# Whitening output pass unrolled over a ring of nineteen buffers with early loads, plus a new gate on the second half of each gather

A Trainium2 kernel in raw Bass, reviewed for correctness before it was run.

## The reference

~~~python
import numpy as np
import jax
import jax.numpy as jnp
def _softmax(x, axis=-1):
    return jax.nn.softmax(x, axis=axis)
def _gelu(x):
    return jax.nn.gelu(x, approximate=True)
def _silu(x):
    return jax.nn.silu(x)
def _sigmoid(x):
    return jax.nn.sigmoid(x)
def _layernorm(x, axis=-1, eps=1e-5):
    m = jnp.mean(x, axis=axis, keepdims=True)
    v = jnp.var(x, axis=axis, keepdims=True)
    return (x - m) / jnp.sqrt(v + eps)
def _scatter_add(tgt, idx, src, axis=0):
    return tgt.at[idx].add(src)
def _segment_sum(src, seg, n):
    return jax.ops.segment_sum(src, seg, n)
kernel_name = 'mk_conv_preact_d2_conv_nchw256_b7780a'
def setup_inputs(seed: int = 0):
    np.random.seed(seed)
    _w = jnp.asarray
    def _rec_inputs():
        import jax
        import jax.numpy as jnp
        _gk = jax.random.key(seed)
        x = -0.000125 + 0.9999 * jax.random.normal(jax.random.fold_in(_gk, 1), (8, 256, 128, 128), jnp.float32)
        return x
    x = _rec_inputs()
    def _L0_conv_setup():
        import jax, jax.numpy as jnp
        import numpy as np
        FEAT, HEADS, GROUPS = (256, 8, 4)
        HD = FEAT // HEADS
        def conv2d(x, w, b, pad):
            y = jax.lax.conv_general_dilated(x, w, (1, 1), [(pad, pad), (pad, pad)], dimension_numbers=('NCHW', 'OIHW', 'NCHW'))
            return y + b[None, :, None, None]
        def _sample_one(img, grid):
            C, H, W = img.shape
            ix = ((grid[..., 0] + 1.0) * W - 1.0) * 0.5
            iy = ((grid[..., 1] + 1.0) * H - 1.0) * 0.5
            x0 = jnp.floor(ix)
            y0 = jnp.floor(iy)
            x1 = x0 + 1.0
            y1 = y0 + 1.0
            w00 = (x1 - ix) * (y1 - iy)
            w01 = (ix - x0) * (y1 - iy)
            w10 = (x1 - ix) * (iy - y0)
            w11 = (ix - x0) * (iy - y0)
            def g(xq, yq, w):
                valid = (xq >= 0) & (xq <= W - 1) & (yq >= 0) & (yq <= H - 1)
                xc = jnp.clip(xq, 0, W - 1).astype(jnp.int32)
                yc = jnp.clip(yq, 0, H - 1).astype(jnp.int32)
                return img[:, yc, xc] * (w * valid)[None]
            return g(x0, y0, w00) + g(x1, y0, w01) + g(x0, y1, w10) + g(x1, y1, w11)
        _sample = jax.vmap(jax.vmap(_sample_one))
        key = jax.random.key(seed)
        ks = jax.random.split(key, 8)
        B, C, H, W = (8, FEAT, 128, 128)
        x = jax.random.normal(ks[0], (B, C, H, W), jnp.float32)
        offset_w = 0.01 * jax.random.normal(ks[1], (2 * GROUPS, C, 3, 3), jnp.float32)
        offset_b = jnp.zeros((2 * GROUPS,), jnp.float32)
        mod_w = 0.01 * jax.random.normal(ks[2], (GROUPS, C, 3, 3), jnp.float32)
        mod_b = jnp.ones((GROUPS,), jnp.float32)
        kv_w = 0.02 * jax.random.normal(ks[3], (2 * C, C, 1, 1), jnp.float32)
        kv_b = jnp.zeros((2 * C,), jnp.float32)
        out_w = 0.02 * jax.random.normal(ks[4], (C, C, 1, 1), jnp.float32)
        out_b = jnp.zeros((C,), jnp.float32)
        return dict(x=x, offset_w=offset_w, offset_b=offset_b, mod_w=mod_w, mod_b=mod_b, kv_w=kv_w, kv_b=kv_b, out_w=out_w, out_b=out_b)
    _L0_conv_all = _L0_conv_setup()
    _L0_conv_in = {k: v for k, v in _L0_conv_all.items() if k in ('offset_w', 'offset_b', 'mod_w', 'mod_b', 'kv_w', 'kv_b', 'out_w', 'out_b', )}
    del _L0_conv_all
    def _L1_conv_setup():
        import jax, jax.numpy as jnp
        import numpy as np
        EPS = 0.0001
        def _zca_forward(x, weight, bias, groups=16):
            N, C, H, W = x.shape
            G = groups
            c = C // G
            M = N * H * W
            xf = jnp.transpose(x, (1, 0, 2, 3)).reshape(C, M)
            mu = jnp.mean(xf, axis=1, keepdims=True)
            xc = xf - mu
            xg = xc.reshape(G, c, M)
            cov = jnp.einsum('gim,gjm->gij', xg, xg) / M
            cov = cov + EPS * jnp.eye(c, dtype=x.dtype)
            e, v = jnp.linalg.eigh(cov)
            inv_sqrt = jax.lax.rsqrt(e)
            proj = jnp.einsum('gik,gk,gjk->gij', v, inv_sqrt, v)
            xw = jnp.einsum('gij,gjm->gim', proj, xg).reshape(C, M)
            out = xw * weight + bias
            return jnp.transpose(out.reshape(C, N, H, W), (1, 0, 2, 3))
        key = jax.random.key(seed)
        k1, k2 = jax.random.split(key)
        N, C, H, W = (64, 256, 56, 56)
        x = jax.random.normal(k1, (N, C, H, W), dtype=jnp.float32)
        weight = jax.random.uniform(k2, (C, 1), dtype=jnp.float32)
        bias = jnp.zeros((C, 1), dtype=jnp.float32)
        return {'x': x, 'weight': weight, 'bias': bias}
    _L1_conv_all = _L1_conv_setup()
    _L1_conv_in = {k: v for k, v in _L1_conv_all.items() if k in ('weight', 'bias', )}
    del _L1_conv_all
    return {
        "x": x,
        "L0_conv_offset_w": _L0_conv_in["offset_w"],
        "L0_conv_offset_b": _L0_conv_in["offset_b"],
        "L0_conv_mod_w": _L0_conv_in["mod_w"],
        "L0_conv_mod_b": _L0_conv_in["mod_b"],
        "L0_conv_kv_w": _L0_conv_in["kv_w"],
        "L0_conv_kv_b": _L0_conv_in["kv_b"],
        "L0_conv_out_w": _L0_conv_in["out_w"],
        "L0_conv_out_b": _L0_conv_in["out_b"],
        "L1_conv_weight": _L1_conv_in["weight"],
        "L1_conv_bias": _L1_conv_in["bias"],
    }
def reference(x, L0_conv_offset_w, L0_conv_offset_b, L0_conv_mod_w, L0_conv_mod_b, L0_conv_kv_w, L0_conv_kv_b, L0_conv_out_w, L0_conv_out_b, L1_conv_weight, L1_conv_bias):
    import jax
    import jax.numpy as jnp
    def _L0_conv_ref(x, offset_w, offset_b, mod_w, mod_b, kv_w, kv_b, out_w, out_b):
        import jax, jax.numpy as jnp
        import numpy as np
        FEAT, HEADS, GROUPS = (256, 8, 4)
        HD = FEAT // HEADS
        def conv2d(x, w, b, pad):
            y = jax.lax.conv_general_dilated(x, w, (1, 1), [(pad, pad), (pad, pad)], dimension_numbers=('NCHW', 'OIHW', 'NCHW'))
            return y + b[None, :, None, None]
        def _sample_one(img, grid):
            C, H, W = img.shape
            ix = ((grid[..., 0] + 1.0) * W - 1.0) * 0.5
            iy = ((grid[..., 1] + 1.0) * H - 1.0) * 0.5
            x0 = jnp.floor(ix)
            y0 = jnp.floor(iy)
            x1 = x0 + 1.0
            y1 = y0 + 1.0
            w00 = (x1 - ix) * (y1 - iy)
            w01 = (ix - x0) * (y1 - iy)
            w10 = (x1 - ix) * (iy - y0)
            w11 = (ix - x0) * (iy - y0)
            def g(xq, yq, w):
                valid = (xq >= 0) & (xq <= W - 1) & (yq >= 0) & (yq <= H - 1)
                xc = jnp.clip(xq, 0, W - 1).astype(jnp.int32)
                yc = jnp.clip(yq, 0, H - 1).astype(jnp.int32)
                return img[:, yc, xc] * (w * valid)[None]
            return g(x0, y0, w00) + g(x1, y0, w01) + g(x0, y1, w10) + g(x1, y1, w11)
        _sample = jax.vmap(jax.vmap(_sample_one))
        B, C, H, W = x.shape
        offsets = conv2d(x, offset_w, offset_b, 1)
        mod = 1.0 + jnp.tanh(conv2d(x, mod_w, mod_b, 1))
        kv = conv2d(x, kv_w, kv_b, 0)
        v = kv[:, C:].reshape(B, HEADS, HD, H, W)
        g_idx = jnp.arange(HEADS) % GROUPS
        off = offsets.reshape(B, GROUPS, 2, H, W)[:, g_idx]
        xx = jnp.arange(W, dtype=x.dtype)[None, :]
        yy = jnp.arange(H, dtype=x.dtype)[:, None]
        px = xx + off[:, :, 0]
        py = yy + off[:, :, 1]
        gx = 2.0 * px / (W - 1) - 1.0
        gy = 2.0 * py / (H - 1) - 1.0
        grid = jnp.stack([gx, gy], axis=-1)
        sampled = _sample(v, grid) * mod[:, g_idx][:, :, None]
        out = sampled.reshape(B, C, H, W)
        return conv2d(out, out_w, out_b, 0)
    def _L1_conv_ref(x, weight, bias):
        import jax, jax.numpy as jnp
        import numpy as np
        EPS = 0.0001
        def _zca_forward(x, weight, bias, groups=16):
            N, C, H, W = x.shape
            G = groups
            c = C // G
            M = N * H * W
            xf = jnp.transpose(x, (1, 0, 2, 3)).reshape(C, M)
            mu = jnp.mean(xf, axis=1, keepdims=True)
            xc = xf - mu
            xg = xc.reshape(G, c, M)
            cov = jnp.einsum('gim,gjm->gij', xg, xg) / M
            cov = cov + EPS * jnp.eye(c, dtype=x.dtype)
            e, v = jnp.linalg.eigh(cov)
            inv_sqrt = jax.lax.rsqrt(e)
            proj = jnp.einsum('gik,gk,gjk->gij', v, inv_sqrt, v)
            xw = jnp.einsum('gij,gjm->gim', proj, xg).reshape(C, M)
            out = xw * weight + bias
            return jnp.transpose(out.reshape(C, N, H, W), (1, 0, 2, 3))
        return _zca_forward(x, weight, bias)
    def _gn(v, G=32, eps=1e-5):
        B_, C_, H_, W_ = v.shape
        g = v.reshape(B_, G, C_ // G, H_, W_)
        m = jnp.mean(g, axis=(2, 3, 4), keepdims=True)
        s = jnp.var(g, axis=(2, 3, 4), keepdims=True)
        return ((g - m) / jnp.sqrt(s + eps)).reshape(v.shape)
    def _ln_c(v, eps=1e-6):
        m = jnp.mean(v, axis=1, keepdims=True)
        s = jnp.var(v, axis=1, keepdims=True)
        return (v - m) / jnp.sqrt(s + eps)
    def _ln_t(v, eps=1e-5):
        m = jnp.mean(v, axis=-1, keepdims=True)
        s = jnp.var(v, axis=-1, keepdims=True)
        return (v - m) / jnp.sqrt(s + eps)
    def _to_tokens(v):
        B_, C_, H_, W_ = v.shape
        return v.reshape(B_, C_, H_ * W_).transpose(0, 2, 1)
    def _from_tokens(t, like):
        B_, C_, H_, W_ = like.shape
        return t.transpose(0, 2, 1).reshape(B_, C_, H_, W_)
    x = x + _L0_conv_ref(_gn(x), L0_conv_offset_w, L0_conv_offset_b, L0_conv_mod_w, L0_conv_mod_b, L0_conv_kv_w, L0_conv_kv_b, L0_conv_out_w, L0_conv_out_b)
    x = x + _L1_conv_ref(_gn(x), L1_conv_weight, L1_conv_bias)
    return x
_drawn_inputs = setup_inputs
def setup_inputs(seed=0):
    import zlib
    import numpy as np
    out = dict(_drawn_inputs(seed))
    spreads = {'L0_conv_offset_b': (0.0, 0.368),
     'L0_conv_mod_b': (1.0, 0.6),
     'L0_conv_kv_b': (0.0, 0.1),
     'L0_conv_out_b': (0.0, 0.1),
     'L1_conv_bias': (0.0, 0.1)}
    factors = {'L0_conv_mod_w': 3.19}
    for name, (base, spread) in spreads.items():
        noise = np.random.default_rng([zlib.crc32(name.encode()), seed]).standard_normal(out[name].shape)
        drawn = base * np.exp(spread * noise) if base else spread * noise
        out[name] = jnp.asarray(drawn.astype(out[name].dtype))
    for name, factor in factors.items():
        out[name] = (out[name] * factor).astype(out[name].dtype)
    return out
~~~

## The kernel before

This version passed the check below.

Parts that the change does not touch are left out, as marked.

~~~python
from contextlib import ExitStack
import concourse.bass as bass
from concourse import mybir
ALU = mybir.AluOpType
ACT = mybir.ActivationFunctionType
AX_X = mybir.AxisListType.X
F32 = mybir.dt.float32
U32 = mybir.dt.uint32
P = 128
C, H, W = 256, 128, 128
PIX = H * W
CC = C // P
G = 4
CG = C // G
NTAP = 9
NO = 3 * G
NT = NTAP * NO
NA = C + NT
ROWS = 4
BP = ROWS * W
BLOCKS = H // ROWS
PAIRS = BLOCKS // 2
NJ = ROWS * G
PATCH = 4 * CG
ENT = 2 * CG
VROWS = H
VROW = G * W * ENT
IMG = VROWS * VROW
QR = 2 * ROWS
NQ = H // QR
NH = NJ // 2
RING = 4
SHORT = 2
SAMP_FREE = 4
GRAM_FULL = 3
Y_FREE = 3
HELD = 12
EARLY = 7
AGAIN = tuple(range(HELD, PAIRS))
YB = 4 * BP
NY = CC * PIX // YB
GN1 = 8
GZ = 16
EPS_GN, EPS_Z = 1e-5, 1e-4
MAGIC = 12582912.0
def newton_factors():
    low, factors = (EPS_Z / (4 * GZ)) ** 0.5, []
    while low < 1 - 1e-9:
        f = min(2.6, 3 / (1 + low + low * low)) ** 0.5
        factors.append(f)
        low = min(f * r * (3 - (f * r) ** 2) / 2 for r in (low, 1.0))
    return factors
FACTORS = newton_factors()
def deform_zca_kernel(nc, B, x, wA, biasA, bias_off, wO, bias_o, w_z, bias_z, out):
    v2 = [nc.dram_tensor(f"v2_{j}", [IMG], F32, kind="Internal").ap() for j in range(2)]
    x1 = nc.dram_tensor("x1", [B, CC, P, PIX], F32, kind="Internal").ap()
    x_v = x.rearrange("b (c p) h w -> b p c (h w)", p=P)
    out_v = out.rearrange("b (c p) h w -> b p c (h w)", p=P)
    x1_v = x1.rearrange("b c p n -> b p c n")
    v2_flat = [v.rearrange("(a n) -> a n", a=1) for v in v2]
    v2_rows = [v.rearrange("(r x e) -> x r e", x=W, e=ENT) for v in v2]
    ctx = ExitStack()
    with ctx:
        def sb(name, shape, dt=F32):
            return ctx.enter_context(nc.sbuf_tensor(name, shape, dt))
        def ps(name):
            return ctx.enter_context(nc.psum_tensor(name, [P, 512], F32))
        def sem(name):
            return ctx.enter_context(nc.semaphore(name))
# ... lines 70 to 156 left out
        xr_ld = [sem(f"xr_ld{m}") for m in range(2)]
        x1_st = [sem(f"x1_st{m}") for m in range(2)]
        psG_full = [sem(f"psG_full{j}") for j in range(2)]
        psG_free = sem("psG_free")
        wh_v = sem("wh_v")
        wh_p = sem("wh_p")
        wh_a = sem("wh_a")
        ns_t = sem("ns_t")
        ns_zy = sem("ns_zy")
        ns_zt = sem("ns_zt")
        ns_new = sem("ns_new")
        map_v = sem("map_v")
        piece_ld = [sem(f"piece_ld{j}") for j in range(NY)]
        y_mm = sem("y_mm")
        y_add = sem("y_add")
        y_st = [sem(f"y_st{j}") for j in range(NY)]
        small = tsum[:, :, :].rearrange("p r n -> p (r n)")
        mean_all = mean_bc[:, :, :].rearrange("p c n -> p (c n)")
        taps_all = taps[:, :, :, :].rearrange("p m r n -> p (m r n)")
        x1T_all = x1T[:, :, :, :].rearrange("p r c n -> p (r c n)")
        sampT_all = sampT[:, :, :].rearrange("p c n -> p (c n)")
        wB_all = wB[:, :, :].rearrange("p c n -> p (c n)")
        def area(base, at, n):
            return base[:, at:at + n]
        def alone(eng):
            eng.sem_inc(passed, 1)
        def run(eng, image, first_conv):
            image(None, None, None, 0)
            first_conv()
            image(None, None, 0, 1)
            image(None, 0, 1, 2)
            with eng.Fori(1, B - 2) as b:
                image(b - 1, b, b + 1, b + 2)
            image(B - 3, B - 2, B - 1, None)
# ... lines 191 to 217 left out
        def xa_turn(b, q):
            return (b * (PAIRS // 2) + q - HELD // 2) * 16 + 16
        def samples_turn(b, i, j):
            if isinstance(b, int) and isinstance(i, int) and b == i == j == 0:
                return 0
            late = isinstance(b, int) and isinstance(i, int) and (b, i) == (B - 1, PAIRS - 1)
            return (b * PAIRS + i) * 4 + 2 * j - (0 if late else 1)
        def x1_turn(b, i, j):
            early = isinstance(b, int) and isinstance(i, int) and b == B - 1 and \
                (i, j) in ((PAIRS - 2, 1), (PAIRS - 1, 0), (PAIRS - 1, 1))
# ... lines 228 to 268 left out
        Y = area(x1T_all, 256, CC * P).rearrange("p (c n) -> p c n", n=P)
        Z = area(x1T_all, 512, CC * P).rearrange("p (c n) -> p c n", n=P)
        T = area(x1T_all, 768, CC * P).rearrange("p (c n) -> p c n", n=P)
        rowsT = area(sampT_all, 0, CC * 4 * P).rearrange("p (c k n) -> p c k n", k=4, n=P)
        dg = area(wB_all, 0, CC * P).rearrange("p (c n) -> p c n", n=P)
        pw = area(wB_all, 256, CC * P).rearrange("p (c n) -> p c n", n=P)
        amap = area(mean_all, 0, CC * P).rearrange("p (c n) -> p c n", n=P)
        i15 = area(wB_all, 512, P)
        cnow = area(biasB, CC * P, CC)
        y_buf = [mem[:, :, :, :].rearrange("p c j n -> p (c j n)") for mem in (*xa_mem, xs_mem)]
        y_buf += [v[:, half * ROWS:(half + 1) * ROWS, :, :, :].rearrange("p r g k e -> p (r g k e)")
                  for v in vring for half in range(2)]
        y_buf += [weight[:, :]]
        y_buf += [area(p_n[:, :, :].rearrange("p j e -> p (j e)"), k * YB, YB)
                  for p_n in patch for k in range(2)]
        y_half = [j // (PIX // YB) for j in range(NY)]
        y_at = [j % (PIX // YB) * YB for j in range(NY)]
        y_bank = ((*psO, *psA), (*psT, psI, psG))
        mark = {}
        P_STATS = {0: 1, B - 1: CC * (B - 1) + 2}
        P_ROWS = P_STATS[B - 1] + 1
        P_GRAM = {0: P_STATS[0] + 1, B - 1: P_ROWS + CC}
        P_CROSS = P_GRAM[B - 1] + CC
        P_TRACE = P_CROSS + CC
        P_PW = P_TRACE + 1
        P_CST = P_PW + CC
        @block.sync
        def _(eng):
            def pixels(b, i):
                return x_v[bass.ds(b, 1), :, :, bass.ds(eng.snap(i * (2 * BP)), 2 * BP)]\
                    .rearrange("a p c n -> (a p) c n")
            def load_s(b, i):
                src = pixels(b, i)
                eng.wait_ge(st_used, (b - 2) * PAIRS + i + 1)
                alone(eng)
                eng.dma_start(xs_mem[:, :, :, :].rearrange("p c j n -> p c (j n)"), src)\
                   .then_inc(st_ld, 16)
            def load_a(b, i, m):
                if stays(b, i):
                    return
                src = pixels(b, i)
                eng.wait_ge(row_full[1][ROWS - 1], b * PAIRS + i)
                alone(eng)
                eng.dma_start(xa_mem[m][:, :, :, :].rearrange("p c j n -> p c (j n)"), src)\
                   .then_inc(xa_ld[m], 16)
            def load_r(b, i, m, q):
                src = pixels(b, i)
                eng.wait_ge(x1_st[m], (b * (PAIRS // 2) + q) * 16 + 16)
                alone(eng)
                eng.dma_start(xr_mem[m][:, :, :, :].rearrange("p c j n -> p c (j n)"), src)\
                   .then_inc(xr_ld[m], 16)
            def image(p, g, a, s):
                if a is None and g is None:
                    for i in AGAIN:
                        eng.dma_start(passing[i - HELD], x_v[s, :, :, i * (2 * BP):(i + 1) * (2 * BP)])\
                           .then_inc(piece_ld[i], 16)
                    for n in range(RING):
                        eng.dma_start(held_two[n], x_v[s, :, :, n * (4 * BP):(n + 1) * (4 * BP)])\
                           .then_inc(piece_ld[2 * n], 16)
                    for i in range(2 * RING, HELD):
                        if i >= HELD - 2:
                            eng.wait_ge(st0_used, i - (HELD - 2) + 1)
                            alone(eng)
                        eng.dma_start(held[i], x_v[s, :, :, i * (2 * BP):(i + 1) * (2 * BP)])\
                           .then_inc(piece_ld[i], 16)
                    for n in range(RING):
                        eng.sem_inc(piece_ld[2 * n + 1], 16)
                    return
                def load_second(n):
                    before = freed_by(n)
                    eng.wait_ge(st0_used, len(AGAIN) if before is None else PAIRS + before + 1)
                    if before is None and n >= 2:
                        eng.wait_ge(row_full[1][ROWS - 1], PAIRS - 2 + n % 4)
                    alone(eng)
                    eng.dma_start(second_at(n), x_v[1, :, :, n * (2 * BP):(n + 1) * (2 * BP)])\
                       .then_inc(piece_ld[(n + HELD) % PAIRS], 16)
                def pair(i, m, q):
                    first, last = ends(i)
                    ca, ci, cm, cq = conv_of(a, s, i, m, q)
                    if g is None and first:
                        for n in range(2):
                            load_second(n)
                    if g is None and last:
                        for n in range(EARLY, PAIRS):
                            load_second(n)
                        eng.wait_ge(st0_used, 2 * PAIRS)
                    if ca is not None:
                        load_a(ca, ci, cm)
                    if g is None and i % 2 == 0 and 2 <= i // 2 + 1 < EARLY:
                        load_second(i // 2 + 1)
                    if g is not None and s is not None and first:
                        load_s(s, 0)
                    if g is not None and s is not None and not last:
                        load_s(s, i + 1)
                    if g is not None:
                        load_r(g, i, m, q)
                pairs(eng, pair, g is None)
            def first_conv():
                load_a(0, 0, 0)
            run(eng, image, first_conv)
            for j in range(2):
                eng.wait_ge(psG_full[j], B * PAIRS + GRAM_FULL)
                eng.wait_ge(x1_st[j], B * (PAIRS // 2) * 16 + 16)
                eng.wait_ge(v_st[j], B * (PAIRS // 2) * 32 + 16)
            for j in range(NY):
                eng.dma_start(y_buf[j], x1_v[0, :, y_half[j], y_at[j]:y_at[j] + YB]).then_inc(piece_ld[j], 16)
            with eng.Fori(1, B) as b:
                for j in range(NY):
                    eng.wait_ge(y_st[j], b * 16)
                    alone(eng)
                    eng.dma_start(y_buf[j], x1_v[bass.ds(b, 1), :, y_half[j], y_at[j]:y_at[j] + YB]
                                  .rearrange("a p n -> (a p) n")).then_inc(piece_ld[j], 16)
            for j in range(NY):
                eng.wait_ge(y_st[j], B * 16)
        @block.vector
        def _(eng):
            def setup():
                eng.wait_ge(consts, 11)
                eng.tensor_tensor(grid[:, :, :], grid[:, :, :],
                                  off_b[:, 0:2 * G].unsqueeze(1).to_broadcast([P, H, 2 * G]), ALU.add)\
                   .then_inc(setup_v, 1)
                eng.tensor_scalar(first_patch[:, :, :], first_patch[:, :, :], float(W * ENT), None, ALU.mult)\
                   .then_inc(setup_v, 1)
                eng.wait_ge(setup_v, 2)
                eng.wait_ge(blanks, 5)
            def take_stats(b, i, j):
                eng.wait_ge(st_ld, ((b - 2) * PAIRS + i) * 16 + 16)
                for c in range(CC):
                    ins = eng.bn_stats(bst[:, c, bass.ds(i * 2 + j, 1), :]
                                       .rearrange("p a s -> p (a s)"), xs[j][:, c, :])
                if j == 1:
                    ins.then_inc(st_used, 1)
            def second_stats(pieces):
                for n in pieces:
                    eng.wait_ge(piece_ld[(n + HELD) % PAIRS], 32)
                    for c in range(CC):
                        for k in range(2):
                            ins = eng.bn_stats(bst[:, c, n * 2 + k, :], second_at(n)[:, c, k * BP:(k + 1) * BP])
                    ins.then_inc(st0_used, 1)
            NS = 7
            def prep(b):
# ... lines 410 to 420 left out
                else:
                    eng.wait_ge(st_used, (b - 1) * PAIRS + 1)
                if not isinstance(b, int):
                    alone(eng)
# ... lines 425 to 449 left out
            def conv_out(b, i, m, q, j, rows, wide, shared=False):
                top = ends(i)[0]
                for r in rows:
                    k, row = r % 2, j * ROWS + r
                    eng.wait_ge(row_full[j][r], b * PAIRS + i + 2)
                    if row == 0:
                        eng.wait_ge(v_st[m], (b * (PAIRS // 2) + q) * 32 + 16)
                    if row == QR - 1:
                        eng.wait_ge(v_dup, (b * PAIRS + i) * 5 + 2)
# ... lines 459 to 476 left out
            def sum_taps(b, q, m, more):
                bottom = ends(q)[1] and not more
                for k in range(2):
                    eng.wait_ge(psA_free[k], (b * PAIRS + q) * 4 + (5 if bottom else 7))
                if bottom:
                    eng.wait_ge(edge, 1)
# ... lines 483 to 550 left out
            def sample(b, i, m, q, j, h):
# ... lines 552 to 557 left out
                for u in range(2):
# ... lines 559 to 576 left out
                    eng.wait_ge(weighted[j][h][u], turn)
                    eng.tensor_tensor(total, part[:, :, 2, :], total, ALU.add).then_inc(added[j][h][u][0], 1)
                    eng.wait_ge(added[j][h][u][0], turn)
                    eng.tensor_tensor(total, part[:, :, 1, :], total, ALU.add).then_inc(added[j][h][u][1], 1)
                    eng.wait_ge(added[j][h][u][1], turn)
                    if h == u == 0 and not (isinstance(b, int) and isinstance(i, int) and b == i == 0):
                        eng.wait_ge(psT_free[CC - 1], samples_turn(b, i - 1, j) + SAMP_FREE + 1)
                    eng.tensor_tensor(half[:, t:t + NH // 2, :], part[:, :, 0, :], total, ALU.add)\
                       .then_inc((taken[j][h], sampled[j][h])[u], 1)
# ... lines 586 to 592 left out
            def gram_add(b, i):
                eng.wait_ge(psG_full[1], b * PAIRS + i + 1 + GRAM_FULL)
                eng.wait_ge(psG_free, b * PAIRS + i + 1)
                gb = gram[:, bass.ds(b, 1), :, :].rearrange("p a c n -> p (a c n)")
# ... lines 597 to 603 left out
            def images_in(lo, hi):
# ... lines 605 to 621 left out
                mark["w_variance", lo] = done
                eng.wait_ge(wh_a, 2 if final else 1)
                step(eng.reciprocal(rs[:, :, lo:hi], var[:, :, lo:hi]))
                step(eng.tensor_tensor(g_b[:, :, lo:hi], gm[:, :, lo:hi], rs[:, :, lo:hi], ALU.mult))
# ... lines 626 to 648 left out
                for c in range(CC):
                    for b in range(lo, hi):
# ... lines 651 to 655 left out
                        else:
                            step(eng.scalar_tensor_tensor(cov[:, c, :], psA[k % 2][:, 0:P],
                                                          rs[:, c, b:b + 1], cov[:, c, :],
                                                          ALU.mult, ALU.add))
            def image(p, g, a, s):
                if a is None and g is None:
                    for i in (*AGAIN, *range(HELD)):
                        src = held[i] if i < HELD else passing[i - HELD]
                        if not (i < 2 * RING and i % 2):
                            eng.wait_ge(piece_ld[i], 16)
                        for c in range(CC):
                            for n in range(2):
# ... lines 668 to 730 left out
                if a is None and s is None:
                    residual(*block_of(g, PAIRS - 1, 1))
                    gram_add(g, PAIRS - 1)
            def first_conv():
                eng.wait_ge(const_ld, 16 * 7)
                prep(0)
# ... lines 737 to 760 left out
            for n, f in enumerate(FACTORS):
# ... lines 762 to 769 left out
                ins.then_inc(ns_new, 1)
            eng.wait_ge(ns_new, len(FACTORS) + 1)
            eng.wait_ge(wh_a, 3)
            step(eng.reciprocal(srt, srt))
            for c in range(CC):
                step(eng.tensor_scalar(dg[:, c, :], ident[:, :], wz_sb[:, c:c + 1], None, ALU.mult))
            mark["w_root_of_cov"] = done
            for c in range(CC):
                eng.wait_ge(wh_p, P_PW + c)
                step(eng.tensor_scalar(pw[:, c, :], psA[c][:, 0:P], srt[:, c:c + 1], None, ALU.mult))
                step(eng.tensor_scalar(gmu[:, c, :], g_b[:, c, :], mu[:, c:c + 1], None, ALU.add))
            mark["w_pw"] = done
            for c in range(CC):
                eng.wait_ge(wh_p, P_CST + CC - 1)
                step(eng.tensor_scalar(cst[:, c, :], psG[:, c * B:(c + 1) * B], -1.0,
                                       bz_sb[:, c:c + 1], ALU.mult, ALU.add))
            with eng.Fori(0, B) as b:
                eng.wait_ge(y_add, b * NY + Y_FREE)
                for c in range(CC):
                    eng.tensor_scalar(amap[:, c, :], pw[:, c, :], rs[:, c, bass.ds(b, 1)], None,
                                      ALU.mult).then_inc(map_v, 1)
                    eng.tensor_copy(cnow[:, c:c + 1], cst[:, c, bass.ds(b, 1)]).then_inc(map_v, 1)
                eng.wait_ge(map_v, (b + 1) * (2 * CC))
                alone(eng)
                for j in range(NY):
                    eng.wait_ge(y_mm, b * NY + j + 1)
                    c = y_half[j]
                    for k in range(YB // 512):
                        part = y_buf[j][:, k * 512:(k + 1) * 512]
                        ins = eng.scalar_tensor_tensor(part, y_bank[j % 2][k][:, :],
                                                       cnow[:, c:c + 1], part, ALU.add, ALU.add)
                    ins.then_inc(y_add, 1)
        @block.gpsimd
        def _(eng):
            for free in (st_used, *row_full[0], *row_full[1], *psO_free,
                         *psO_full, psG_free, *psA_free, psI_free, v_dup):
                eng.sem_inc(free, 1)
            for free in (*sampled[0], *sampled[1]):
                eng.sem_inc(free, 2)
            for free in psT_free:
                eng.sem_inc(free, SAMP_FREE)
            eng.sem_inc(y_add, Y_FREE)
            for gram_end in psG_full:
                eng.sem_inc(gram_end, GRAM_FULL)
            eng.memset(ident[:, :], 0.0).then_inc(zeros, 1)
            eng.memset(shift[:, :, :], 0.0).then_inc(zeros, 1)
            eng.memset(avg8[:, :], 1.0 / GN1).then_inc(zeros, 1)
            eng.memset(same16[:, :], 1.0).then_inc(zeros, 1)
            eng.wait_ge(zeros, 4)
            eng.affine_select(out=ident[:, :], in_=ident[:, :], compare_op=ALU.not_equal, fill=1.0,
                              base=0, pattern=[[-1, P]], channel_multiplier=1).then_inc(consts, 1)
            for d in range(3):
                eng.affine_select(out=shift[:, d, :], in_=shift[:, d, :], compare_op=ALU.not_equal,
                                  fill=1.0, base=1 - d, pattern=[[-1, P]],
# ... lines 824 to 835 left out
            eng.iota(grid[:, :, 0:G], pattern=[[0, H], [0, G]], base=0, channel_multiplier=1,
                     allow_small_or_imprecise_dtypes=True).then_inc(consts, 1)
            eng.iota(grid[:, :, G:2 * G], pattern=[[1, H], [0, G]], base=0, channel_multiplier=0,
                     allow_small_or_imprecise_dtypes=True).then_inc(consts, 1)
            eng.iota(first_patch[:, :, :], pattern=[[0, QR], [1, G]], base=G, channel_multiplier=0,
                     allow_small_or_imprecise_dtypes=True).then_inc(consts, 1)
            eng.memset(taps[:, 0, 0, :], 0.0).then_inc(blanks, 1)
            eng.memset(x1T[:, :, :, :], 1.0).then_inc(blanks, 1)
            eng.memset(gram[:, :, :, :], 0.0).then_inc(blanks, 1)
            eng.memset(vring[0][:, QR, :, 0, :], 0.0).then_inc(blanks, 1)
            eng.memset(vring[1][:, QR, :, 0, :], 0.0).then_inc(blanks, 1)
            def gather(b, k, i, m, j):
                n = 2 * m + j
                eng.wait_ge(sampled[j][1], b * PAIRS + i + 1)
                if j == 0:
                    eng.wait_ge(placed, b * NQ + i + 1)
                alone(eng)
                for t in range(NJ):
                    at = (i * 2 + j) * NJ + t
                    if t == NH:
                        eng.wait_ge(psG_full[j], b * PAIRS + i + GRAM_FULL - 2)
                        alone(eng)
                    eng.indirect_dma_start(
                        out=patch[n][:, t, :], out_offset=None, in_=v2_flat[k],
                        in_offset=bass.IndirectOffsetOnAxis(ap=index[:, at:at + 1], axis=1),
                    ).then_inc(got[n][t // NH], 16)
            with eng.Fori(0, B // 2) as h:
                for k in range(2):
                    b = h * 2 + k
                    for j in range(2):
                        eng.wait_ge(v_st[j], (b + 1) * (PAIRS // 2 * 32) + 16)
                    alone(eng)
                    for i in range(PAIRS):
                        for j in range(2):
                            gather(b, k, i, i % 2, j)
        def images_in_tensor(eng, lo, hi):
# ... lines 872 to 876 left out
            if hi == B:
                eng.wait_ge(wh_v, mark["w_means"])
                for c in range(CC):
# ... lines 880 to 882 left out
                    eng.matmul(psT[c][0:1, 3 * P:4 * P], mu[:, c:c + 1], ident[:, :],
                               start=True, stop=True).then_inc(wh_p, 1)
            eng.wait_ge(wh_v, mark["w_scaled", lo])
            for c in range(CC):
                for b in range(lo, hi):
# ... lines 888 to 890 left out
                    eng.matmul(psA[k % 2][:, 0:P], scr[:, c, b, :], ident[:, :],
                               start=True, stop=True).then_inc(wh_p, 1)
        def whiten_tensor(eng):
            images_in_tensor(eng, B - 1, B)
            eng.wait_ge(wh_v, mark["w_rows"])
            for c in range(CC):
# ... lines 897 to 900 left out
                eng.matmul(psO[c][:, 0:P], rowsT[0:1, c, 3, :], T[0:1, c, :],
                           start=False, stop=True).then_inc(wh_p, 1)
            eng.wait_ge(wh_v, mark["w_trace"])
            eng.matmul(psI[:, 0:CC], same16[:, :], tr, start=True, stop=True).then_inc(wh_p, 1)
            for n in range(len(FACTORS)):
                eng.wait_ge(ns_new, n + 1)
# ... lines 907 to 919 left out
            for c in range(CC):
                eng.matmul(psG[:, c * B:(c + 1) * B], pw[:, c, :], gmu[:, c, :],
                           start=True, stop=True).then_inc(wh_p, 1)
        @block.tensor
        def _(eng):
            eng.wait_ge(consts, 11)
            eng.wait_ge(const_ld, 16 * 7)
            def prep(b):
                eng.wait_ge(st_v, b * 7 + 3)
                eng.wait_ge(psI_free, b * 2 + 1)
                eng.matmul(psI[:, 0:CC * 2], avg8[:, :], mv[:, :, :].rearrange("p c k -> p (c k)"),
                           start=True, stop=True).then_inc(psI_full, 1)
                eng.wait_ge(w_ready, (b + 1) * 4)
                eng.wait_ge(psI_free, b * 2 + 2)
# ... lines 934 to 937 left out
            def conv_rows(b, i, m, q, j, rows, wide):
                if j == 0 and 0 in rows and not stays(b, i):
                    eng.wait_ge(xa_ld[m], xa_turn(b, q))
                for r in rows:
# ... lines 942 to 945 left out
                    for c in range(CC):
                        row = held[i][:, c, (j * ROWS + r) * W:(j * ROWS + r + 1) * W] if stays(b, i) \
                            else xa[m][j][:, c, r * W:(r + 1) * W]
                        mm = eng.matmul(conv_bank[wide][r][:, 0:NA], row,
                                        wB[:, c, :], start=(c == 0), stop=(c == CC - 1))
                    mm.then_inc(row_full[j][r], 1)
            def offsets(b, q, more, wide):
                eng.wait_ge(summed[1], b * NQ + q + 1)
# ... lines 954 to 959 left out
            def turn_samples(b, i, m, q, j):
                for h in range(2):
                    eng.wait_ge(sampled[j][h], b * PAIRS + i + 3)
                for c in range(CC):
                    eng.wait_ge(psT_free[c], samples_turn(b, i, j) + SAMP_FREE)
                    for r in range(ROWS):
                        mm = eng.transpose(psT[c][:, r * W:(r + 1) * W],
                                           samp[j][:, r, c * P:(c + 1) * P], ident[:, :])
                    mm.then_inc(psT_full[c], 1)
            def out_conv(b, i, m, q, j):
                for h in range(CC):
                    eng.wait_ge(psT_free[h], samples_turn(b, i, j) + SAMP_FREE + 1)
                for o in range(CC):
                    eng.wait_ge(psO_free[o], (b * PAIRS + i) * 2 + j + 1)
# ... lines 974 to 977 left out
            def turn_x1(b, i, m, q, j):
                for o in range(CC):
                    eng.wait_ge(psO_free[o], (b * PAIRS + i) * 2 + j + 2)
                for h in range(2):
                    eng.wait_ge(psT_free[h], x1_turn(b, i, j) + SAMP_FREE)
                    for r in range(2):
                        for c in range(CC):
                            at = (r * CC + c) * P
                            row = 2 * h + r
                            mm = eng.transpose(psT[h][:, at:at + P],
                                               xr[m][j][:, c, row * W:(row + 1) * W], ident[:, :])
                    mm.then_inc(psT_full[h], 1)
            def gram_block(b, i, m, q, j):
                opens, closes = j == 0, j == 1
                for h in range(2):
                    eng.wait_ge(psT_free[h], x1_turn(b, i, j) + SAMP_FREE + 1)
                if opens:
                    eng.wait_ge(psG_free, b * PAIRS + i + 1)
                for c in range(CC):
                    for r in range(ROWS):
                        mm = eng.matmul(psG[:, c * (P + 1):(c + 1) * (P + 1)], x1T[:, r, c, 0:P],
                                        x1T[:, r, c, :], start=(opens and c == 0 and r == 0),
                                        stop=(closes and c == CC - 1 and r == ROWS - 1))
                mm.then_inc(psG_full[j], 1)
            def image(p, g, a, s):
                if a is None and g is None:
                    return
                def pair(i, m, q):
# ... lines 1006 to 1008 left out
                    for j in range(2):
# ... lines 1010 to 1027 left out
                        else:
# ... lines 1029 to 1050 left out
                            if not alongside:
                                prep(ca)
                                conv(range(ROWS))
                    if a is None and s is None and isinstance(i, int) and i == 1:
                        images_in_tensor(eng, 0, B - 1)
                pairs(eng, pair, g is None)
                if a is None and s is None:
                    end = block_of(g, PAIRS - 1, 1)
                    turn_samples(*end)
                    out_conv(*end)
                    turn_x1(*end)
                    gram_block(*end)
            def first_conv():
                prep(0)
                for j in range(2):
                    conv_rows(0, 0, 0, 0, j, range(ROWS), True)
            run(eng, image, first_conv)
            whiten_tensor(eng)
            with eng.Fori(0, B) as b:
                eng.wait_ge(map_v, (b + 1) * (2 * CC))
                alone(eng)
                for j in range(NY):
                    eng.wait_ge(piece_ld[j], b * 16 + 48)
                    eng.wait_ge(y_add, b * NY + j - 1 + Y_FREE)
                    for k in range(YB // 512):
                        mm = eng.matmul(y_bank[j % 2][k][:, :], amap[:, y_half[j], :],
                                        y_buf[j][:, k * 512:(k + 1) * 512], start=True, stop=True)
                    mm.then_inc(y_mm, 1)
        @block.scalar
        def _(eng):
            for dst, src in ((wA_sb[:, :, :], wA.rearrange("(c p) n -> p c n", p=P)),
                             (wO_sb[:, :, :], wO.rearrange("(c p) n -> p c n", p=P)),
                             (biasA_sb[:, :], biasA.partition_broadcast(P)),
                             (off_b[:, :], bias_off.partition_broadcast(P)),
                             (bo_sb[:, :], bias_o), (wz_sb[:, :], w_z), (bz_sb[:, :], bias_z)):
                eng.dma_start(dst, src).then_inc(const_ld, 16)
            for n, store in enumerate((*v_st, *x1_st)):
                eng.dma_start(opening[:, n, :], bias_o).then_inc(store, 16)
            def root(b):
# ... lines 1090 to 1094 left out
            def dup(b, i, m, j, rows):
                low = j * ROWS + rows[0]
                eng.wait_ge(v_row, (b * PAIRS + i) * QR + low + len(rows))
                if low == 0:
                    eng.activation(vring[m][:, 0, :, 0, :], vring[1 - m][:, QR, :, 0, :], ACT.Copy)\
                       .then_inc(v_dup, 1)
                eng.activation(vring[m][:, low:low + len(rows), :, 1, :],
                               vring[m][:, low + 1:low + len(rows) + 1, :, 0, :], ACT.Copy)\
                   .then_inc(v_dup, 1)
            def v_store(b, k, i, m, j):
                row = eng.snap(i * (2 * NJ) + j * NJ)
                eng.wait_ge(v_dup, (b * PAIRS + i) * 5 + 4 + 2 * j)
                eng.dma_start(v2_rows[k][:, bass.ds(row, NJ), :],
                              vring[m][:, j * ROWS:(j + 1) * ROWS, :, :, :].rearrange("p r g k e -> p (r g) (k e)"))\
                   .then_inc(v_st[m], 16)
            def samples_out(b, i, m, q, j):
                eng.wait_ge(psO_full[CC - 1], (b * PAIRS + i) * 2 + j + 1)
                for h in range(CC):
                    eng.wait_ge(psT_full[h], samples_turn(b, i, j) + 1)
                    eng.activation(sampT[:, h, :], psT[h][:, :], ACT.Copy).then_inc(psT_free[h], 1)
            def x1_store(b, i, m):
                at = eng.snap(i * (2 * BP))
                bb = eng.snap(b) if not isinstance(b, int) else b
                for o in range(CC):
                    eng.wait_ge(psO_free[o], (b * PAIRS + i) * 2 + 3)
                eng.dma_start(x1_v[bass.ds(bb, 1), :, :, bass.ds(at, 2 * BP)]
                              .rearrange("a p c n -> (a p) c n"),
                              xr_mem[m][:, :, :, :].rearrange("p c j n -> p c (j n)"))\
                   .then_inc(x1_st[m], 16)
            def x1_out(b, i, m, q, j):
                eng.wait_ge(psG_full[1 - j], b * PAIRS + i + j + GRAM_FULL)
                for h in range(2):
                    eng.wait_ge(psT_full[h], x1_turn(b, i, j) + 1)
                    eng.activation(x1T[:, 2 * h:2 * h + 2, :, 0:P].rearrange("p r c n -> p (r c) n"),
                                   psT[h][:, :].rearrange("p (q n) -> p q n", n=P), ACT.Copy)\
                       .then_inc(psT_free[h], 1)
            def modulation(b, q):
                eng.wait_ge(mod_in, b * NQ + q + 1)
                eng.activation(pm["th"][:, :, :], pm["tm"][:, :, :], ACT.Tanh).then_inc(mod_out, 1)
            def image(p, g, a, s, k):
                def pair(i, m, q):
                    first, last = ends(i)
                    ca, ci, cm, cq = conv_of(a, s, i, m, q)
                    prepare = last and ca is not None
                    for j in range(2):
# ... lines 1140 to 1173 left out
            for j in range(2):
                for rows in ((0, 1), (2, 3)):
                    dup(0, 0, 0, j, rows)
                v_store(0, 0, 0, 0, j)
            image(None, None, 0, 1, 0)
            image(None, 0, 1, 2, 1)
            image(0, 1, 2, 3, 0)
            with eng.Fori(1, B // 2 - 1) as h:
                for k in range(2):
                    image(h * 2 + k - 1, h * 2 + k, h * 2 + k + 1, h * 2 + k + 2, 1 - k)
            image(B - 3, B - 2, B - 1, None, 1)
            image(B - 2, B - 1, None, None, None)
            root_of_images(B - 1, B)
            eng.wait_ge(wh_v, mark["w_root"])
            eng.activation(srt, tr, ACT.Sqrt).then_inc(wh_a, 1)
            with eng.Fori(0, B) as b:
                for j in range(NY):
                    eng.wait_ge(y_add, b * NY + j + 1 + Y_FREE)
                    eng.dma_start(out_v[bass.ds(b, 1), :, y_half[j], y_at[j]:y_at[j] + YB]
                                  .rearrange("a p n -> (a p) n"), y_buf[j])\
                       .then_inc(y_st[j], 16)
def kernel(x, L0_conv_offset_w, L0_conv_offset_b, L0_conv_mod_w, L0_conv_mod_b, L0_conv_kv_w,
           L0_conv_kv_b, L0_conv_out_w, L0_conv_out_b, L1_conv_weight, L1_conv_bias):
    import numpy as np
    import concourse.bacc as bacc
    from concourse.bass_utils import run_bass_kernel_spmd
    arr = lambda a: np.ascontiguousarray(a)
    B = x.shape[0]
    heads = C // 32
    perm = np.arange(C).reshape(heads // G, G, 32).transpose(1, 0, 2).reshape(-1)
    order = np.arange(2 * G).reshape(G, 2).T.reshape(-1)
    kv_w = np.asarray(L0_conv_kv_w)[C:, :, 0, 0][perm]
    kv_b = np.asarray(L0_conv_kv_b)[C:][perm]
# ... lines 1207 to 1219 left out
    args = [nc.dram_tensor(n, a.shape, mybir.dt.from_np(a.dtype), kind="ExternalInput").ap()
            for n, a in arrays.items()]
    out = nc.dram_tensor("out_dram", x.shape, F32, kind="ExternalOutput").ap()
# ... lines 1223 to 1226 left out
~~~

## The change

The final pass, which applies each image's whitening map to `x1` and adds it back, now cycles 128 pieces through 19 buffers instead of tying each of 16 buffers to one piece position. The two `xr_mem` buffers and `samp_mem` join the ring, and the loops over images are unrolled so that each piece's buffer and wait values are constants. The first seven pieces of image 0 are loaded before the last image is sampled, into buffers that the convolution and the statistics no longer need. The second half of each gather is paced by the transposes of samples (`psT_full`) rather than by the Gram product, and the later loads of image 1 wait for image 0's value stores.

~~~diff
--- before.py
+++ after.py
@@ -31,15 +31,18 @@
 NH = NJ // 2
 RING = 4
 SHORT = 2
 SAMP_FREE = 4
+TURN_FULL = 9
 GRAM_FULL = 3
 Y_FREE = 3
 HELD = 12
 EARLY = 7
 AGAIN = tuple(range(HELD, PAIRS))
 YB = 4 * BP
 NY = CC * PIX // YB
+NB = 19
+IDLE = 7
 GN1 = 8
 GZ = 16
 EPS_GN, EPS_Z = 1e-5, 1e-4
 MAGIC = 12582912.0
@@ -166,11 +169,13 @@
         ns_zt = sem("ns_zt")
         ns_new = sem("ns_new")
         map_v = sem("map_v")
         piece_ld = [sem(f"piece_ld{j}") for j in range(NY)]
+        y_ld = [*piece_ld, *(sem(f"y_ld{n}") for n in range(NY, NB))]
+        y_ld_from = [2 * 16 if n < NY else 0 for n in range(NB)]
         y_mm = sem("y_mm")
         y_add = sem("y_add")
-        y_st = [sem(f"y_st{j}") for j in range(NY)]
+        y_st = [sem(f"y_st{n}") for n in range(NB)]
         small = tsum[:, :, :].rearrange("p r n -> p (r n)")
         mean_all = mean_bc[:, :, :].rearrange("p c n -> p (c n)")
         taps_all = taps[:, :, :, :].rearrange("p m r n -> p (m r n)")
         x1T_all = x1T[:, :, :, :].rearrange("p r c n -> p (r c n)")
@@ -280,8 +285,11 @@
                   for v in vring for half in range(2)]
         y_buf += [weight[:, :]]
         y_buf += [area(p_n[:, :, :].rearrange("p j e -> p (j e)"), k * YB, YB)
                   for p_n in patch for k in range(2)]
+        y_buf += [mem[:, :, :, :].rearrange("p c j n -> p (c j n)") for mem in xr_mem]
+        y_buf += [samp_mem[:, :, :, :].rearrange("p j r n -> p (j r n)")]
+        assert len(y_buf) == NB
         y_half = [j // (PIX // YB) for j in range(NY)]
         y_at = [j % (PIX // YB) * YB for j in range(NY)]
         y_bank = ((*psO, *psA), (*psT, psI, psG))
         mark = {}
@@ -335,8 +343,10 @@
                         eng.sem_inc(piece_ld[2 * n + 1], 16)
                     return
                 def load_second(n):
                     before = freed_by(n)
+                    if n == EARLY:
+                        eng.wait_ge(v_st[1], PAIRS // 2 * 32 + 16)
                     eng.wait_ge(st0_used, len(AGAIN) if before is None else PAIRS + before + 1)
                     if before is None and n >= 2:
                         eng.wait_ge(row_full[1][ROWS - 1], PAIRS - 2 + n % 4)
                     alone(eng)
@@ -364,23 +374,36 @@
                         load_r(g, i, m, q)
                 pairs(eng, pair, g is None)
             def first_conv():
                 load_a(0, 0, 0)
-            run(eng, image, first_conv)
+            def load_y(n):
+                b, j = divmod(n, NY)
+                eng.dma_start(y_buf[n % NB], x1_v[b, :, y_half[j], y_at[j]:y_at[j] + YB]).then_inc(y_ld[n % NB], 16)
+            image(None, None, None, 0)
+            first_conv()
+            image(None, None, 0, 1)
+            image(None, 0, 1, 2)
+            with eng.Fori(1, B - 2) as b:
+                image(b - 1, b, b + 1, b + 2)
+            image(B - 3, B - 2, B - 1, None)
+            eng.wait_ge(row_full[1][ROWS - 1], B * PAIRS + 1)
+            eng.wait_ge(st_used, (B - 2) * PAIRS + 1)
+            for j in range(2):
+                eng.wait_ge(v_st[j], B * (PAIRS // 2) * 32 + 16)
+                eng.wait_ge(x1_st[j], (PAIRS // 2) * 16 + 16)
+            for n in range(IDLE):
+                load_y(n)
+            image(B - 2, B - 1, None, None)
             for j in range(2):
                 eng.wait_ge(psG_full[j], B * PAIRS + GRAM_FULL)
                 eng.wait_ge(x1_st[j], B * (PAIRS // 2) * 16 + 16)
-                eng.wait_ge(v_st[j], B * (PAIRS // 2) * 32 + 16)
-            for j in range(NY):
-                eng.dma_start(y_buf[j], x1_v[0, :, y_half[j], y_at[j]:y_at[j] + YB]).then_inc(piece_ld[j], 16)
-            with eng.Fori(1, B) as b:
-                for j in range(NY):
-                    eng.wait_ge(y_st[j], b * 16)
-                    alone(eng)
-                    eng.dma_start(y_buf[j], x1_v[bass.ds(b, 1), :, y_half[j], y_at[j]:y_at[j] + YB]
-                                  .rearrange("a p n -> (a p) n")).then_inc(piece_ld[j], 16)
-            for j in range(NY):
-                eng.wait_ge(y_st[j], B * 16)
+            for n in range(IDLE, NB):
+                load_y(n)
+            for n in range(NB, B * NY):
+                eng.wait_ge(y_st[n % NB], n // NB * 16)
+                load_y(n)
+            for n in range(NB):
+                eng.wait_ge(y_st[n], (B * NY - 1 - n) // NB * 16 + 16)
         @block.vector
         def _(eng):
             def setup():
                 eng.wait_ge(consts, 11)
@@ -782,21 +805,20 @@
             for c in range(CC):
                 eng.wait_ge(wh_p, P_CST + CC - 1)
                 step(eng.tensor_scalar(cst[:, c, :], psG[:, c * B:(c + 1) * B], -1.0,
                                        bz_sb[:, c:c + 1], ALU.mult, ALU.add))
-            with eng.Fori(0, B) as b:
+            for b in range(B):
                 eng.wait_ge(y_add, b * NY + Y_FREE)
                 for c in range(CC):
-                    eng.tensor_scalar(amap[:, c, :], pw[:, c, :], rs[:, c, bass.ds(b, 1)], None,
+                    eng.tensor_scalar(amap[:, c, :], pw[:, c, :], rs[:, c, b:b + 1], None,
                                       ALU.mult).then_inc(map_v, 1)
-                    eng.tensor_copy(cnow[:, c:c + 1], cst[:, c, bass.ds(b, 1)]).then_inc(map_v, 1)
+                    eng.tensor_copy(cnow[:, c:c + 1], cst[:, c, b:b + 1]).then_inc(map_v, 1)
                 eng.wait_ge(map_v, (b + 1) * (2 * CC))
-                alone(eng)
                 for j in range(NY):
                     eng.wait_ge(y_mm, b * NY + j + 1)
                     c = y_half[j]
                     for k in range(YB // 512):
-                        part = y_buf[j][:, k * 512:(k + 1) * 512]
+                        part = y_buf[(b * NY + j) % NB][:, k * 512:(k + 1) * 512]
                         ins = eng.scalar_tensor_tensor(part, y_bank[j % 2][k][:, :],
                                                        cnow[:, c:c + 1], part, ALU.add, ALU.add)
                     ins.then_inc(y_add, 1)
         @block.gpsimd
@@ -807,8 +829,10 @@
             for free in (*sampled[0], *sampled[1]):
                 eng.sem_inc(free, 2)
             for free in psT_free:
                 eng.sem_inc(free, SAMP_FREE)
+            for full in psT_full:
+                eng.sem_inc(full, TURN_FULL)
             eng.sem_inc(y_add, Y_FREE)
             for gram_end in psG_full:
                 eng.sem_inc(gram_end, GRAM_FULL)
             eng.memset(ident[:, :], 0.0).then_inc(zeros, 1)
@@ -852,9 +876,9 @@
                 alone(eng)
                 for t in range(NJ):
                     at = (i * 2 + j) * NJ + t
                     if t == NH:
-                        eng.wait_ge(psG_full[j], b * PAIRS + i + GRAM_FULL - 2)
+                        eng.wait_ge(psT_full[0], b * (4 * PAIRS) + i * 4 + 2 * j + TURN_FULL - 8)
                         alone(eng)
                     eng.indirect_dma_start(
                         out=patch[n][:, t, :], out_offset=None, in_=v2_flat[k],
                         in_offset=bass.IndirectOffsetOnAxis(ap=index[:, at:at + 1], axis=1),
@@ -1065,17 +1089,17 @@
                 for j in range(2):
                     conv_rows(0, 0, 0, 0, j, range(ROWS), True)
             run(eng, image, first_conv)
             whiten_tensor(eng)
-            with eng.Fori(0, B) as b:
+            for b in range(B):
                 eng.wait_ge(map_v, (b + 1) * (2 * CC))
-                alone(eng)
                 for j in range(NY):
-                    eng.wait_ge(piece_ld[j], b * 16 + 48)
+                    n = b * NY + j
+                    eng.wait_ge(y_ld[n % NB], y_ld_from[n % NB] + n // NB * 16 + 16)
                     eng.wait_ge(y_add, b * NY + j - 1 + Y_FREE)
                     for k in range(YB // 512):
                         mm = eng.matmul(y_bank[j % 2][k][:, :], amap[:, y_half[j], :],
-                                        y_buf[j][:, k * 512:(k + 1) * 512], start=True, stop=True)
+                                        y_buf[n % NB][:, k * 512:(k + 1) * 512], start=True, stop=True)
                     mm.then_inc(y_mm, 1)
         @block.scalar
         def _(eng):
             for dst, src in ((wA_sb[:, :, :], wA.rearrange("(c p) n -> p c n", p=P)),
@@ -1109,9 +1133,9 @@
                    .then_inc(v_st[m], 16)
             def samples_out(b, i, m, q, j):
                 eng.wait_ge(psO_full[CC - 1], (b * PAIRS + i) * 2 + j + 1)
                 for h in range(CC):
-                    eng.wait_ge(psT_full[h], samples_turn(b, i, j) + 1)
+                    eng.wait_ge(psT_full[h], samples_turn(b, i, j) + TURN_FULL + 1)
                     eng.activation(sampT[:, h, :], psT[h][:, :], ACT.Copy).then_inc(psT_free[h], 1)
             def x1_store(b, i, m):
                 at = eng.snap(i * (2 * BP))
                 bb = eng.snap(b) if not isinstance(b, int) else b
@@ -1123,9 +1147,9 @@
                    .then_inc(x1_st[m], 16)
             def x1_out(b, i, m, q, j):
                 eng.wait_ge(psG_full[1 - j], b * PAIRS + i + j + GRAM_FULL)
                 for h in range(2):
-                    eng.wait_ge(psT_full[h], x1_turn(b, i, j) + 1)
+                    eng.wait_ge(psT_full[h], x1_turn(b, i, j) + TURN_FULL + 1)
                     eng.activation(x1T[:, 2 * h:2 * h + 2, :, 0:P].rearrange("p r c n -> p (r c) n"),
                                    psT[h][:, :].rearrange("p (q n) -> p q n", n=P), ACT.Copy)\
                        .then_inc(psT_free[h], 1)
             def modulation(b, q):
@@ -1185,14 +1209,13 @@
             image(B - 2, B - 1, None, None, None)
             root_of_images(B - 1, B)
             eng.wait_ge(wh_v, mark["w_root"])
             eng.activation(srt, tr, ACT.Sqrt).then_inc(wh_a, 1)
-            with eng.Fori(0, B) as b:
-                for j in range(NY):
-                    eng.wait_ge(y_add, b * NY + j + 1 + Y_FREE)
-                    eng.dma_start(out_v[bass.ds(b, 1), :, y_half[j], y_at[j]:y_at[j] + YB]
-                                  .rearrange("a p n -> (a p) n"), y_buf[j])\
-                       .then_inc(y_st[j], 16)
+            for n in range(B * NY):
+                b, j = divmod(n, NY)
+                eng.wait_ge(y_add, n + 1 + Y_FREE)
+                eng.dma_start(out_v[b, :, y_half[j], y_at[j]:y_at[j] + YB], y_buf[n % NB])\
+                   .then_inc(y_st[n % NB], 16)
 def kernel(x, L0_conv_offset_w, L0_conv_offset_b, L0_conv_mod_w, L0_conv_mod_b, L0_conv_kv_w,
            L0_conv_kv_b, L0_conv_out_w, L0_conv_out_b, L1_conv_weight, L1_conv_bias):
     import numpy as np
     import concourse.bacc as bacc
~~~

## The check

The check is the build for the chip, then a run in the instruction-level simulator with its race detector on. The run must end, and the outputs must be finite and agree with the reference within bounds. The ways it can end:

A. it passes
B. a data race: two accesses to the same memory (SBUF, PSUM or DRAM) that nothing orders, a PSUM bank conflict among them
C. a semaphore race: a wait that different increments can meet, or an increment or clear that is not ordered with a wait and can change what the wait sees
D. deadlock or hang: instructions wait on each other for ever, whether the build finds the cycle, the simulator stops, or the run times out
E. NaN or inf turns up in an output or on the way
F. wrong values: finite, but they differ from the reference by more than the check allows
G. a read of memory that was never written or still holds another tile's data, or an access out of bounds
H. the build refuses the kernel: no space, an operand or instruction that the hardware rules do not allow, or a check of the builder such as low-precision accumulation
I. the chip stops the program with an error

## The review, before the run

Constants: `B`=8, `PAIRS`=16, `NY`=16, `NB`=19, `IDLE`=7, so there are 128 pieces.

**Early loads (least trusted).** Pieces 0 to 6 land in two `xa_mem`, `xs_mem` and four vring halves.
- `xa_mem`: the last reader is the convolution of (7,15). `row_full[1][3]` starts at 1 and gains 1 per pair. The wait `B * PAIRS + 1` = 129 is its final value.
- `xs_mem`: `st_used` starts at 1 and gains 96. The wait is 97, also final.
- vring: `v_st[j]` starts at 16 and gains 32 for each of 64 pairs. The wait 2064 is final. Each store already waits for `v_dup`, so the vector writes and the scalar copies precede it. The halves cover rows 0 to 7. Row `QR`, read by the other ring's copy, is outside them.
- Source: `x1_st[j]` ≥ 144 is image 0's eighth store on each parity. Earlier `load_r` waits on this engine already exceed it.
- Blocking: sync now holds `load_r(7, 0)` until image 7's value stores finish. Gathers of image 7 need those stores anyway, and nothing before them needs that load.

**Later loads.** Weight, patch, `xr_mem` and `samp_mem` wait for the final `psG_full` and `x1_st`. Gram follows `turn_x1` and `turn_samples` on the PE, and those follow the vector's sampling. The x1 stores have finished reading `xr_mem`. Whitening scratch shown uses `x1T`, `sampT`, `wB`, `mean_bc` and `biasB`, not the three new buffers. The omitted aliases are the remaining unknown. However, the scratch of `images_in` for images 0 to 6 is used while `samp` and `xr` are live, so it should not share them.

**Ring counts.**
- A load n ≥ 19 waits for `n // NB * 16` on `y_st[n % NB]`, exactly the earlier stores of that buffer. Only one DMA per semaphore is in flight.
- `piece_ld` holds 32 after images 0 and 1, matching `y_ld_from`. The three new semaphores start at 0.
- The PE's `y_add` wait is n+2 with an initial 3, so add n−2 is done before its bank is reused. `NY` is even, so `j % 2` alternates across images.
- The vector has waited for every `y_mm` of the previous image before rewriting `amap`, and for its own adds before `cnow`.
- The store waits for n+1 adds. The closing wait counts each buffer's uses correctly.
- Buffer count is 3+4+1+8+2+1 = 19, each 2048 floats.

**Gather gate.** Patch reuse is protected by `sampled[j][1]` ≥ b·16+i+1, unchanged: with initial 2, pair i−2 is done. The new wait only paces. `psT_full[0]` gains 4 per pair. For block K = 32b+2i+j the wait needs 2K−8 turns, ending at turn 2K−9, the sample transpose of block K−4. The old gate was the Gram of block K−6, whose x1 turn is 2K−10. Both need that turn freed by ScalarE. The need for samples of K−4 is already met by the first wait. Pool has issued all gathers before K, so no cycle forms. The irregular last turns are never reached: the largest required turn in image 7 is 53.

The offset 9 is added before `consts`, which the PE awaits. Both scalar waits gained `TURN_FULL`. Early gates stay positive (1, 3, 5, 7).

**`load_second` gate.** `v_st[1]` ≥ 272 is image 0's last odd pair. Its `load_a(0, 15)` was issued in slot 14, before this slot-15 wait. A hang would need vector or scalar to process image 1's late statistics before pair (0,15)'s output. The opening code puts dup and store in the convolution's own slot, so that is unlikely, but the lines are omitted.

**Removed `alone` calls.** These sat after waits, and other places already stack two or three waits before one instruction. Six more semaphores should fit well below 256. Arithmetic is unchanged.

Chances: A 77%, B 8%, C 3%, D 5%, E 1%, F 2%, G 1%, H 2%, I 1%.

Forecast: A

## The result

The version passed the check. It also gave the right result on a Trainium2 chip.

## Which parts matter

Each of these was run through the same check:

- the change without its part at lines 856 to 1077 (from `eng.wait_ge(psG_full[j], b * PAIRS + i + GRAM_FULL - 2)`) of the kernel before: deadlocked ("DeadlockException: Deadlock detected! / simulate(): machine quiescent with 17 timeline(s) still parked — deadlock: /   core 0 I-15506: parked on SemWait { wait: SyncWait { sync_type: semaphore, id: 227, ant_name: Some("piece_ld14"), wait_mode: sem_ge_reg, wait_value: None, wait_reg: Some("PE_tmp_15390") }, receive_overhead_ns: 12 }")
- the change without its part at lines 1113 to 1194 (from `eng.wait_ge(psT_full[h], samples_turn(b, i, j) + 1)`) of the kernel before: failed with a data race ("PsumBankConflict: PSUM bank conflict (core 0): Activation READ(psT0) and the earlier PE WRITE(psT0) both use PSUM bank 3, partitions 0-31, and nothing orders them: the earlier instruction is PE instruction #349 and engine Activation is only synchronized with PE instructions through #345. Two engines may not access one 2048-byte PSUM bank within the same 32-partition quadrant at the same time, reads included and whether or not their bytes overlap (here partitions 0-127 on PE and 0-127 on Activation): the bank is one single-ported RAM per partition and the")

## Why

The two runs with a part left out cover only some of what the change touches. The rest below is by count, and where no run isolates it, that is marked.

**The ring's load counts (one run).** One run kept the old gather gate and the old PE loop, and it deadlocked on `piece_ld14` through a register-held wait. That fits the old line `eng.wait_ge(piece_ld[j], b * 16 + 48)` inside `eng.Fori(0, B)`.

The numbers bear it out. With `load_y` the buffer is `n % NB`, so buffer 14 is filled for n = 14, 33, 52, 71, 90 and 109. That is six loads, and the semaphore ends at 32 + 6·16 = 128. The old wait asks 6·16 + 48 = 144 at b = 6, j = 14.

In code order, the sync engine's `load_y(109)` is the last instruction that raises the semaphore. By the time the PE reaches its piece 110 it has supplied everything that loads up to 127 depend on: load 127 needs the store of piece 108. It then sits there, waiting for an increment that no instruction makes.

The full change avoids this with `y_ld_from[n % NB] + n // NB * 16 + 16`. The base is 32 for the first 16 semaphores, already raised by images 0 and 1, and 0 for the three new ones.

This run puts back the gather gate and the PE loop together. The parked wait belongs to the PE loop, not to the gather gate.

**The seed on `psT_full` (one run).** GpSimd now adds `TURN_FULL` = 9 to each `psT_full`. The run with the old ScalarE part failed with a PSUM conflict: an Activation read of `psT0` against a PE write in bank 3.

That follows from the numbers. The old `samples_turn(b, i, j) + 1` is 1 at the first block, and the seed of 9 meets it before any transpose. The change adds `TURN_FULL` to both waits, in `samples_out` and in `x1_out`. Missing either would let that wait pass nine turns early; neither was left out alone.

That part also holds the unrolled store loop, whose own need is not run separately.

**Reuse of ring buffers (count only).** Load n waits `y_st[n % NB]` ≥ `n // NB * 16`, which is every earlier store of that buffer. Each semaphore has at most one DMA in flight. The Trainium skill page "DMA: Bandwidth & Descriptors" asks for one semaphore per in-flight slot, because a later transfer's partial increments can otherwise satisfy the wait. A wait one store too low could load over a piece still being written out; not run.

**Early loads (count only).** Pieces 0 to 6 use `xa_mem`, `xs_mem` and four vring halves. The waits ask 129 on `row_full[1][3]`, 97 on `st_used` and 2064 on each `v_st`. Each is the final value by the seeds and trips shown. The source is covered by `x1_st` ≥ 144. A smaller number on `v_st` could let a load overwrite a buffer whose value store is unfinished; not run.

**Gather gate (count only).** Block K = 32b + 2i + j needs `psT_full[0]` ≥ 2K + 1. The seed of 9 meets that for K up to 4. Patch reuse still rests on the unchanged `sampled[j][1]` wait.

The evidence does not settle whether the `v_st[1]` wait in `load_second` is needed, nor what the lines left out alias. That the full version passed shows only that the combination holds.

## On a chip

This version gave the right result on a Trainium2 chip, so the simulator's verdict was borne out there; how many times it ran and how long it took are not shown. A single correct result cannot rule out a rare ordering fault between DMAs. The Trainium skill page "PSUM — Partial Sum Buffer" adds that a bank collision on the chip raises an error and can corrupt data, near the edge of the overlap even without the error; no such error is reported here.

## The review in hindsight

The forecast was right. The decisive steps were the ring counts and the seed. "`piece_ld` holds 32 after images 0 and 1, matching `y_ld_from`" checks the base, which the old wait shares (48 = 32 + 16). The deadlocked run turns on the other term, the loads counted per buffer: with the old PE loop, the semaphore ends at 128 against a demand of 144. "Both scalar waits gained `TURN_FULL`" is what the run with the PSUM conflict turns on.

One claim was not earned: "Six more semaphores should fit well below 256." The deadlock message gives id 227 to `piece_ld14`. If ids follow declaration order, then `piece_ld15`, three `y_ld`, `y_mm`, `y_add` and nineteen `y_st` bring the last id to 252. The build accepted it, but on that order it fits narrowly. The lines left out hid the total beforehand, so the review should have called it unknown rather than comfortable.

The review also listed the early gates as 1, 3, 5, 7. The value 9 at K = 4 is met by the seed as well, which changes nothing.

## What to carry to other kernels

When a change seeds a semaphore that already has waiters, find every wait on it and raise by the seed each one that must still stand for the same event; here leaving the ScalarE waits alone gave a PSUM conflict. When buffers go from one per position to a ring, recount the loads of each buffer to the last trip and compare them with the waits on every engine, because one engine left on the old numbering hung on a late trip rather than at the start. A run that reverts several parts together shows a need at most for the one that its failure names.
